# A change to a kernel

A Trainium2 kernel in raw Bass. Each change is traced through the code before it is run; then its result is given, and at the end why.

## The inputs

The reference program's inputs, by name, type and shape:

~~~text
L0_attn_hidden_states: float32 [1, 2048, 256]
L0_attn_q_w: float32 [256, 256]
L0_attn_q_b: float32 [256]
L0_attn_k_w: float32 [256, 256]
L0_attn_k_b: float32 [256]
L0_attn_v_w: float32 [256, 256]
L0_attn_v_b: float32 [256]
L0_attn_o_w: float32 [256, 256]
L0_attn_o_b: float32 [256]
L0_ffn_w_gate: float32 [256, 1024]
L0_ffn_w_up: float32 [256, 1024]
L0_ffn_w_down: float32 [1024, 256]
L1_attn_Wq: float32 [256, 2048]
L1_attn_bq: float32 [2048]
L1_attn_Wk: float32 [256, 2048]
L1_attn_bk: float32 [2048]
L1_attn_Wv: float32 [256, 2048]
L1_attn_bv: float32 [2048]
L1_attn_Wo: float32 [2048, 256]
L1_attn_bo: float32 [256]
L1_ffn_Wg: float32 [16, 256]
L1_ffn_W1: float32 [16, 176, 256]
L1_ffn_W3: float32 [16, 176, 256]
L1_ffn_W2: float32 [16, 256, 176]
L1_ffn_Ws1: float32 [352, 256]
L1_ffn_Ws3: float32 [352, 256]
L1_ffn_Ws2: float32 [256, 352]
~~~

## The kernel

This version passes the check below. Parts that the changes do not touch are left out, as marked.

~~~python
from contextlib import ExitStack
import concourse.bass as bass
from concourse import mybir
F32 = mybir.dt.float32
FR = mybir.dt.float32r
BF16 = mybir.dt.bfloat16
ALU = mybir.AluOpType
ACT = mybir.ActivationFunctionType
AX = mybir.AxisListType
P = 128
T = 2048
D = 256
KT = D // P
NT = T // P
CH = 512
NCH = T // CH
TC = CH // P
# ... lines 18 to 27 left out
NH = 16
HD = 128
QC = NH
SCALE = float(1.0 / (HD ** 0.5))
NEG = -1.0e30
FROM = 1
# ... lines 34 to 42 left out
SEMS = {
    "a": ("xn_rdy xT_ps xh_rdy xl_rdy q_ps kv_ps qs_rdy kvs_rdy vh_rdy vl_rdy rel_rdy mn_rdy ex_rdy "
          "f_rdy f_hi f_lo kva_ps kva_add gu_ps th_rdy s_rdy h_rdy ab_rdy win_rdy cnt_rdy hm_rdy "
# ... lines 46 to 52 stand in the diff
def build(nc, d, out):
    with ExitStack() as top:
        def sem(name):
            return top.enter_context(nc.semaphore(name))
        def sbuf(stack, name, shape, dt):
            return stack.enter_context(nc.sbuf_tensor(name, shape, dt))
        sems = {f"{k}_{s}": sem(f"{k}_{s}") for k, names in SEMS.items() for s in names}
        acc = sbuf(top, "acc", [P, NT, D], F32)
# ... lines 61 to 63 left out
        cb = sbuf(top, "cb", [P, NT, E + 1], F32)
        ps = top.enter_context(nc.psum_tensor("ps", [P, 8, CH], F32))
        mv = sbuf(top, "mv", [P, NT, 2], F32)
        rstd = sbuf(top, "rstd", [P, NT], F32)
# ... lines 68 to 72 left out
        with nc.Block() as block:
            @block.sync
            def _(sp):
                sp.dma_start(out[0].rearrange("(t p) d -> p t d", p=P), acc[:]).then_inc(stored, 16)
                sp.wait_ge(stored, 16)
def layer0(nc, top, d, acc, xTh, xTl, ident, ps, mv, rstd, sem, sems, sbuf):
    with ExitStack() as st:
# ... lines 80 to 92 left out
        with ExitStack() as s0:
            stg = sbuf(s0, "stg", [P, 2, STG], F32)
            bst = sbuf(s0, "bst", [P, NT, 6], F32)
            with nc.Block() as block:
                @block.sync
                def _(sp):
                    for h in range(4):
                        sp.dma_start(acc[:, 4 * h:4 * h + 4, :],
                                     d["x"][0, h * CH:(h + 1) * CH].rearrange("(t p) d -> p t d", p=P)).then_inc(x_in, 16)
                    for k in range(W0_COLS // STG):
                        if k >= 2:
                            sp.wait_ge(w_hi, k - 1)
                            sp.wait_ge(w_lo, k - 1)
                        sp.dma_start(stg[:, k % 2, :], d["w0"][:, k * STG:(k + 1) * STG]).then_inc(w_in[k % 2], 16)
                    sp.dma_start(ident[:], d["ident"]).then_inc(c_in, 16)
                    sp.dma_start(bd[:], d["bd"]).then_inc(c_in, 16)
                    sp.dma_start(bqc[:], d["bq0"]).then_inc(c_in, 16)
                    sp.dma_start(bkv[:], d["bkv0"].partition_broadcast(P)).then_inc(c_in, 16)
                    sp.dma_start(bo[:], d["bo0"].partition_broadcast(P)).then_inc(c_in, 16)
                    sp.wait_ge(c_in, 80)
# ... lines 113 to 120 left out
                def _(act):
                    act.wait_ge(sd_done, 1)
                    nc.scalar.activation(rstd[:], rstd[:], ACT.Sqrt).then_inc(sd_done, 1)
                    for k in range(W0_COLS // STG):
                        act.wait_ge(w_in[k % 2], 16 * (k // 2 + 1))
                        nc.scalar.activation(wh[:, k * STG:(k + 1) * STG], stg[:, k % 2, :], ACT.Copy).then_inc(w_hi, 1)
                @block.vector
                def _(dve):
                    dve.wait_ge(x_in, 64)
                    with dve.Fori(0, NT) as i:
                        nc.vector.bn_stats(bst[:, bass.ds(i, 1), :], acc[:, bass.ds(i, 1), :]).then_inc(st_done, 1)
                    dve.wait_ge(st_done, NT)
                    for i in range(NT):
                        nc.vector.bn_aggr(mv[:, i, :], bst[:, i, :]).then_inc(ag_done, 1)
                    dve.wait_ge(ag_done, NT)
                    nc.vector.tensor_scalar(rstd[:], mv[:, :, 1], 1e-5, None, ALU.add).then_inc(sd_done, 1)
                    dve.wait_ge(sd_done, 2)
                    nc.vector.reciprocal(rstd[:], rstd[:]).then_inc(rs_done, 1)
                    for k in range(W0_COLS // STG):
                        dve.wait_ge(w_hi, k + 1)
                        nc.vector.tensor_tensor(wl[:, k * STG:(k + 1) * STG], stg[:, k % 2, :],
                                                wh[:, k * STG:(k + 1) * STG].bitcast(F32), ALU.subtract).then_inc(w_lo, 1)
# ... lines 143 to 145 left out
def layer0_chunks(nc, d, acc, qfh, qfl, ident, ps, mv, rstd, wh, wl, bqc, bkv, kvacc, vh, vl, sems, sbuf):
    with ExitStack() as st:
# ... lines 148 to 150 left out
        qs = xn[:].rearrange("p t d -> p (t d)").rearrange("p (a b) -> p a b", a=KT)
# ... lines 152 to 178 left out
        with nc.Block() as block:
            @block.tensor
            def _(pe):
                with pe.Fori(0, NCH) as n:
# ... lines 183 to 209 left out
                    def gate_up(i):
                        bank = 2 + 2 * (i % 3)
# ... lines 212 to 260 left out
            def _(act):
                with act.Fori(0, NCH) as n:
# ... lines 263 to 278 left out
                    for s in range(2):
                        act.wait_ge(f_rdy, FROM + n * 2 + s + 1)
                        f, hi, lo = feature(s, n)
# ... lines 282 to 299 left out
            def _(pool):
                with pool.Fori(0, NCH) as n:
                    for s in range(2):
# ... lines 303 to 305 left out
                        f, hi, lo = feature(s, n)
# ... lines 307 to 309 left out
            def _(dve):
                with dve.Fori(0, NCH) as n:
# ... lines 312 to 338 left out
                    for i in range(NI0):
                        s = i // 4
                        u = n * NI0 + i
                        bank = 2 + 2 * (i % 3)
# ... lines 343 to 382 left out
def layer0_out(nc, acc, qfh, qfl, ps, mv, rstd, wh, wl, bo, bd, kvacc, sems, sbuf):
    with ExitStack() as st:
# ... lines 385 to 388 left out
        at = sbuf(st, "at", [P, KT, CH], F32)
# ... lines 390 to 394 left out
        with nc.Block() as block:
# ... lines 396 to 436 left out
            def _(dve):
# ... lines 438 to 464 left out
                dve.wait_ge(ag_rdy, FROM + NT)
                nc.vector.tensor_scalar(rstd[:], mv[:, :, 1], 1e-5, None, ALU.add).then_inc(sd, 1)
                dve.wait_ge(sd, FROM + 2)
                nc.vector.reciprocal(rstd[:], rstd[:]).then_inc(sd, 1)
def route(nc, d, acc, xTh, xTl, ident, cb, ps, mv, rstd, sem, sems, sbuf):
    G = 4
    with ExitStack() as st:
# ... lines 472 to 491 left out
        with nc.Block() as block:
            @block.sync
            def _(sp):
                sp.dma_start(wg[:], d["wg"]).then_inc(wg_in, 16)
                sp.dma_start(tie[:].rearrange("p a b -> p (a b)"), d["tie"].partition_broadcast(P)).then_inc(wg_in, 16)
                sp.dma_start(bo[:], d["bo1"].partition_broadcast(P)).then_inc(wg_in, 16)
# ... lines 498 to 519 left out
            def _(act):
                act.wait_ge(wg_in, FROM + 48)
                nc.scalar.activation(wgh[:], wg[:], ACT.Copy).then_inc(wg_hi, 1)
                with act.Fori(0, NCH) as n:
                    act.wait_ge(lg_ps, FROM + n)
                    act.wait_ge(xs_hi, FROM + n)
                    for kt in range(KT):
                        act.wait_ge(xT_ps, FROM + n * KT + kt + 1)
                        nc.scalar.activation(xch[:, kt, :], ps[:, kt, :], ACT.Copy).then_inc(xc_hi, 1)
# ... lines 529 to 531 left out
            def _(pool):
                pool.memset(cb[:, :, E:E + 1], 1.0)
                pool.wait_ge(wg_in, FROM + 48)
                with pool.Fori(0, NCH) as n:
                    pool.wait_ge(xn_rdy, FROM + n * TC + TC)
                    a = acc[:, bass.ds(n * TC, TC), :]
                    nc.gpsimd.tensor_tensor(a, a, bo[:].unsqueeze(1).broadcast_to([P, TC, D]), ALU.add).then_inc(bo_add, 1)
            @block.vector
            def _(dve):
                dve.wait_ge(wg_hi, FROM + 1)
                nc.vector.tensor_tensor(wgl[:], wg[:], wgh[:].bitcast(F32), ALU.subtract).then_inc(wg_lo, 1)
                with dve.Fori(0, NCH) as n:
                    dve.wait_ge(xT_ps, FROM + n * KT)
                    for j in range(TC):
                        t = n * TC + j
                        nc.vector.tensor_scalar(xn[:, j, :], acc[:, bass.ds(t, 1), :].rearrange("p a b -> p (a b)"),
                                                mv[:, bass.ds(t, 1), 0:1].rearrange("p a b -> p (a b)"), rstd[:, bass.ds(t, 1)],
                                                ALU.subtract, ALU.mult).then_inc(xn_rdy, 1)
                    dve.wait_ge(xs_lo, FROM + n)
                    for kt in range(KT):
                        dve.wait_ge(xc_hi, FROM + n * KT + kt + 1)
                        nc.vector.tensor_tensor(xcl[:, kt, :], ps[:, kt, :], xch[:, kt, :].bitcast(F32), ALU.subtract).then_inc(xc_lo, 1)
                    dve.wait_ge(xc_lo, FROM + n * KT + KT)
                    nc.vector.tensor_copy(xTl[:, :, bass.ds(n * CH, CH)], xcl[:].bitcast(F32)).then_inc(xs_lo, 1)
                    nc.vector.tensor_copy(xTh[:, :, bass.ds(n * CH, CH)], xch[:].bitcast(F32)).then_inc(xs_hi, 1)
# ... lines 557 to 563 left out
                    nc.vector.tensor_tensor(ex[:], lg, m1[:].unsqueeze(2).broadcast_to([P, TC, E]), ALU.subtract).then_inc(mx_rdy, 1)
                    dve.wait_ge(ex_rdy, FROM + n + 1)
                    step(2, nc.vector.tensor_reduce(m1[:], ex[:], AX.X, ALU.add))
                    step(3, nc.vector.reciprocal(m1[:], m1[:]))
                    step(4, nc.vector.tensor_tensor(sc[:], ex[:], m1[:].unsqueeze(2).broadcast_to([P, TC, E]), ALU.mult))
                    step(5, nc.vector.tensor_reduce(gm[:], sc[:].rearrange("p t (g e) -> p t g e", g=G), AX.X, ALU.max))
                    row = gm[:].unsqueeze(3).broadcast_to([P, TC, G, G])
                    col = gm[:].unsqueeze(2).broadcast_to([P, TC, G, G])
# ... lines 572 to 574 left out
                    step(7, nc.vector.tensor_tensor(c1, c1, tie[:, 0:G, 0:G].unsqueeze(1).broadcast_to([P, TC, G, G]), ALU.mult))
                    dve.wait_ge(c_rdy, FROM + 2 * n + 1)
                    step(8, nc.vector.tensor_tensor(c0, c0, c1, ALU.add))
                    step(9, nc.vector.tensor_reduce(keep[:], c0, AX.X, ALU.add))
                    step(10, nc.vector.tensor_scalar(keep[:], keep[:], 2.0, None, ALU.is_lt))
                    kb = keep[:].unsqueeze(3).broadcast_to([P, TC, G, E // G])
                    step(11, nc.vector.tensor_tensor(mk[:].rearrange("p t (g e) -> p t g e", g=G),
                                                     sc[:].rearrange("p t (g e) -> p t g e", g=G), kb, ALU.mult))
                    step(12, nc.vector.scalar_tensor_tensor(
                        mk[:].rearrange("p t (g e) -> p (t g) e", g=G), kb.rearrange("p t g e -> p (t g) e"), -1.0,
                        mk[:].rearrange("p t (g e) -> p (t g) e", g=G), ALU.add, ALU.add))
                    row = mk[:].unsqueeze(3).broadcast_to([P, TC, E, E])
                    col = mk[:].unsqueeze(2).broadcast_to([P, TC, E, E])
# ... lines 588 to 590 left out
                    step(14, nc.vector.tensor_tensor(e1, e1, tie[:].unsqueeze(1).broadcast_to([P, TC, E, E]), ALU.mult))
                    dve.wait_ge(c_rdy, FROM + 2 * n + 2)
                    step(15, nc.vector.tensor_tensor(e0, e0, e1, ALU.add))
                    step(16, nc.vector.tensor_reduce(rk[:], e0, AX.X, ALU.add))
                    nc.vector.scalar_tensor_tensor(cb[:, bass.ds(n * TC, TC), 0:E], rk[:], 4.0, sc[:], ALU.is_lt, ALU.mult)
def attention(nc, d, acc, xTh, xTl, ident, ps, sem, sems, sbuf):
    NP = (T * NH) // (NH * P)
    TILE = [NP - 1 - p for p in range(NP)]
    CK = [-(-(t + 1) // TC) for t in TILE]
# ... lines 600 to 602 left out
    NC, NPR = cumc[NP], cump[NP]
    TWO = sum(p == 2 for p in PR)
# ... lines 605 to 629 stand in the diff
        qs = sbuf(st, "qs", [P, T], F32)
        qTh = sbuf(st, "qTh", [P, T], FR)
        qTl = sbuf(st, "qTl", [P, T], FR)
        pr = sbuf(st, "pr", [P, 2, T], F32)
        pth = sbuf(st, "pth", [P, NT, 2, P], FR)
# ... lines 635 to 641 stand in the diff
        bh = sbuf(st, "bh", [P, 1], F32)
        cz = sbuf(st, "cz", [P, P], F32)
# ... lines 644 to 646 left out
        nb = sbuf(st, "nb", [P, 2], F32)
        rs = sbuf(st, "rs", [P, 2, 2], F32)
# ... lines 649 to 655 stand in the diff
            return min(CH, (TILE[p] + 1) * P - c * CH)
        def pair(p, q):
# ... lines 658 to 675 left out
        with nc.Block() as block:
            @block.sync
            def _(sp):
                sp.dma_start(kst[:], d["wkv1"][:, 0, :]).then_inc(k_in, 16)
                for k in range(KT):
                    sp.dma_start(pr[:, k, :], d["wq"][:, k * T:(k + 1) * T]).then_inc(wq_in, 16)
                sp.dma_start(bq[:], d["bq1"]).then_inc(b_in, 16)
                sp.dma_start(bk[:], d["bk1"]).then_inc(b_in, 16)
# ... lines 684 to 691 stand in the diff
                    sp.wait_ge(wo_lo, FROM + h)
                    sp.dma_start(ost[:], d["wo1"][:, bass.ds(h, 1), :].rearrange("p a b -> p (a b)")).then_inc(o_in, 16)
            @block.tensor
            def _(pe):
# ... lines 696 to 728 stand in the diff
                    i = TILE[p]
                    last = c == CK[p] - 1
                    for k, (a, b) in enumerate(PARTS):
                        m = nc.tensor.matmul(ps[:, c, 0:w], qT[a][:, i * P:(i + 1) * P], kT[b][:, c * CH:c * CH + w],
                                             start=k == 0, stop=k == 2 and not last)
                    if last:
                        m = nc.tensor.matmul(ps[:, c, w - P:w], idb[:], czb[:], start=False, stop=True)
                    if c % 2 == 0:
                        m.then_inc(s_ps, 1)
                def turn(p, k, h):
# ... lines 739 to 746 stand in the diff
                        m = nc.tensor.transpose(ps[:, 4 + n % 2, j * P:(j + 1) * P], pr[:, p % 2, t * P:(t + 1) * P], ident[:])
                    m.then_inc(T_ps, 1)
                def pv(m, k, h):
                    A = 2 * (m % NPA)
                    c = chunks(A)[k]
# ... lines 752 to 758 stand in the diff
                        n = 2 * P if t <= TILE[A + 1] else P
                        for e, (s, w) in enumerate(PARTS):
                            q = nc.tensor.matmul(ps[:, 6, 0:n], v2[:, t, s, :], pt[w][:, t, :, :].rearrange("p a b -> p (a b)")[:, 0:n],
                                                 start=k == 0 and j == 0 and e == 0,
                                                 stop=c == 0 and j == group(A, c) - 1 and e == 2, skip_group_check=True)
                    q.then_inc(pv_ps, 1)
                def project(m, h):
                    if m == 0:
                        pe.wait_ge(wo_hi, FROM + h + 1)
                        pe.wait_ge(wo_lo, FROM + h + 1)
# ... lines 769 to 774 left out
                def tile_scores(b, h):
                    for c in chunks(b):
                        if b == 0:
# ... lines 778 to 784 stand in the diff
                                pe.wait_ge(q_hi, FROM + 4 * h + b // TC + 1)
                                pe.wait_ge(q_lo, FROM + 4 * h + b // TC + 1)
                            pe.wait_ge(ex_rdy, FROM + h * NPR + pexp(b - 1, c))
                        qk(b, c)
# ... lines 789 to 795 stand in the diff
                        tile_scores(0, h + 1)
                    m, pvs = ready(i)
# ... lines 798 to 802 left out
                        turn(i, 1, h)
                    if i % 2 == 0 and len(pvs) > 1:
# ... lines 805 to 823 stand in the diff
                with pe.Fori(1, NH - 1) as h:
                    head(h, False, False)
                head(NH - 1, False, True)
                project(NPA - 1, NH - 1)
            @block.scalar
# ... lines 829 to 848 stand in the diff
                    c = chunks(p)[k]
                    n = cumc[p] + k
# ... lines 851 to 854 left out
                    nc.scalar.activation(pth[:, c * TC:c * TC + w, p % 2, :], ps[:, 4 + n % 2, 0:w * P].rearrange("p (t e) -> p t e", t=w),
                                         ACT.Copy).then_inc(pt_hi, 1)
                def exps(p, q, h, start=False):
# ... lines 858 to 866 left out
                    nc.scalar.activation(pr[:, p % 2, q * 2 * CH:q * 2 * CH + w],
                                         ps[:, 2 * q:2 * q + 2, :].rearrange("p a b -> p (a b)")[:, 0:w], ACT.Exp,
                                         bias=nb[:, p % 2:p % 2 + 1], scale=SCALE,
                                         accum_out=rs[:, p % 2, q:q + 1]).then_inc(ex_rdy, 1)
                def out_hi(m, h):
                    act.wait_ge(pv_ps, FROM + h * NPV + (cumv[m + 1] if m >= 0 else 0))
                    act.wait_ge(y_ps, FROM + h * NPA + m)
                    nc.scalar.activation(oTh[:], ps[:, 6, 0:2 * P], ACT.Copy).then_inc(o_hi, 1)
                def step(i, h, first, last):
                    if i + 1 < NP:
                        b, g = i + 1, h
                    else:
# ... lines 879 to 885 stand in the diff
                        hi(i, k, h)
                    if b or not last:
                        exps(b, PR[b] - 1, g)
                    for k in range(early, min(2, CK[i])):
# ... lines 890 to 899 stand in the diff
                        nc.scalar.activation(woh[:], ost[:], ACT.Copy).then_inc(wo_hi, 1)
                    if i in QAT:
                        q_split(h, QAT[i])
                    if i == 2 and not last:
                        wk_split(h + 1)
                    if i == QNEXT and not last:
                        q_split(h + 1, 0)
                for k in range(KT):
                    act.wait_ge(wq_in, FROM + 32)
                    nc.scalar.activation(wqh[:, k, :], pr[:, k, :], ACT.Copy).then_inc(wq_hi, 1)
                act.wait_ge(b_in, FROM + 48)
# ... lines 911 to 917 stand in the diff
                exps(0, 0, 0, True)
                for i in range(NP):
# ... lines 920 to 924 left out
                    step(i, NH - 1, False, True)
                out_hi(NPA - 1, NH - 1)
# ... lines 927 to 956 stand in the diff
                with pool.Fori(1, NH - 1) as h:
                    for i in range(NP):
# ... lines 959 to 961 left out
            @block.vector
            def _(dve):
# ... lines 964 to 974 stand in the diff
                        dve.wait_ge(k_hi, FROM + g * 4 + 4 - r)
                        s = slice(r * CH, (r + 1) * CH)
                        nc.vector.scalar_tensor_tensor(kTl[:, s], ps[:, bank, :], bh[:, 0:1], kTh[:, s].bitcast(F32),
                                                       ALU.add, ALU.subtract).then_inc(pj_rd, 1)
# ... lines 979 to 987 stand in the diff
                    nc.vector.tensor_tensor(qTl[:, c], qs[:, c], qTh[:, c].bitcast(F32), ALU.subtract).then_inc(q_lo, 1)
                def maximum(p, q, h):
                    dve.wait_ge(s_ps, FROM + h * NPR + cump[p] + PR[p] - q)
                    nc.vector.tensor_reduce(mx[:, p % 2, q:q + 1], ps[:, 2 * q:2 * q + 2, :].rearrange("p a b -> p (a b)")[:, 0:pair(p, q)],
                                            AX.X, ALU.max).then_inc(mx_s, 1)
                def bias(p, h):
                    dve.wait_ge(mx_s, FROM + h * NPR + cump[p + 1])
# ... lines 995 to 999 left out
                def lo(p, k, h):
# ... lines 1001 to 1005 left out
                    nc.vector.tensor_tensor(ptl[:, s, p % 2, :], ps[:, 4 + n % 2, 0:w * P].rearrange("p (t e) -> p t e", t=w),
                                            pth[:, s, p % 2, :].bitcast(F32), ALU.subtract).then_inc(pt_lo, 1)
                def row_sum(q, h):
                    dve.wait_ge(ex_rdy, FROM + h * NPR + cump[q + 1])
                    src = rs[:, q % 2, 0:1]
                    if PR[q] == 2:
                        nc.vector.tensor_tensor(src, src, rs[:, q % 2, 1:2], ALU.add).then_inc(rsum, 1)
                        dve.wait_ge(rsum, FROM + h * TWO + q + 1)
                    nc.vector.reciprocal(ri[:, q % 4:q % 4 + 1], src).then_inc(rs_rdy, 1)
                def out_lo(m, h):
                    dve.wait_ge(o_hi, FROM + h * NPA + m + 1)
                    nc.vector.tensor_tensor(oTl[:], ps[:, 6, 0:2 * P], oTh[:].bitcast(F32), ALU.subtract).then_inc(o_lo, 1)
                def add(f, h):
# ... lines 1019 to 1023 left out
                    nc.vector.scalar_tensor_tensor(acc[:, t, :], ps[:, 7, (f % 2) * D:(f % 2 + 1) * D], ri[:, q % 4:q % 4 + 1],
                                                   acc[:, t, :], ALU.mult, ALU.add).then_inc(y_add, 1)
                def tile_bias(b, h):
                    for q in range(PR[b] - 1, -1, -1):
                        maximum(b, q, h)
                    bias(b, h)
# ... lines 1030 to 1036 stand in the diff
                        tile_bias(i + 1, h)
                    elif not last:
                        tile_bias(0, h + 1)
# ... lines 1040 to 1049 stand in the diff
                    if i in QAT:
                        q_split(h, QAT[i])
                    if i == QNEXT and not last:
                        q_split(h + 1, 0)
                def head(h, first, last):
                    for i in range(NP):
                        step(i, h, first, last)
                for k in range(KT):
# ... lines 1058 to 1064 stand in the diff
                head(0, True, False)
                with dve.Fori(1, NH - 1) as h:
# ... lines 1067 to 1070 left out
                add(NP - 2, h)
                add(NP - 1, h)
def experts(nc, d, acc, xTh, xTl, ident, cb, ps, sem, sems, sbuf):
# ... lines 1074 to 1078 left out
    with ExitStack() as st:
# ... lines 1080 to 1092 left out
        with nc.Block() as block:
            @block.sync
            def _(sp):
                sp.dma_start(wst[:], d["wexp"][:, 0:GT, :]).then_inc(w_in, 16)
                with sp.Fori(1, NG) as g:
                    sp.wait_ge(w_hi, FROM + g * GT)
                    sp.wait_ge(w_lo, FROM + g * GT)
                    sp.dma_start(wst[:], d["wexp"][:, bass.ds(g * GT, GT), :]).then_inc(w_in, 16)
            @block.tensor
            def _(pe):
# ... lines 1103 to 1110 left out
                with pe.Fori(0, NG) as g:
                    def up(u):
# ... lines 1113 to 1120 left out
                        bank = 3 * (u % 2)
# ... lines 1122 to 1133 left out
                    def down(u):
# ... lines 1135 to 1138 left out
                        for t in range(TC):
                            for i, (a, b) in enumerate(PARTS):
                                m = nc.tensor.matmul(ps[:, 6 + t // 2, (t % 2) * D:(t % 2 + 1) * D],
                                                     hp[a][:, u % RING, t * P:(t + 1) * P], w[b][:, k, W2:W2 + D],
                                                     start=k == 0 and i == 0 and t % 2 == 0, stop=k == GT - 1 and i == 2,
                                                     skip_group_check=True)
# ... lines 1145 to 1151 left out
            def _(act):
                for n in range(NCH):
                    act.wait_ge(cT_ps, FROM + n + 1)
                    nc.scalar.activation(cTh[:, n * CH:(n + 1) * CH], ps[:, 0, :], ACT.Copy).then_inc(ct_hi, 1)
                with act.Fori(0, NG) as g:
                    act.wait_ge(w_in, FROM + 16 * g + 16)
                    for k in range(GT):
                        act.wait_ge(y_ps, FROM + g * U)
                        nc.scalar.activation(wh[:, k, :], wst[:, k, :], ACT.Copy).then_inc(w_hi, 1)
                    def split(u):
# ... lines 1162 to 1164 left out
                        nc.scalar.activation(hh[:, u % RING, :], h32[:, u % 3, :], ACT.Copy).then_inc(h_hi, 1)
# ... lines 1166 to 1173 left out
            def _(pool):
                with pool.Fori(0, NG) as g:
                    for u in range(U):
                        pool.wait_ge(h_hi, FROM + g * U + u + 1)
                        nc.gpsimd.tensor_tensor(hl[:, u % RING, :], h32[:, u % 3, :], hh[:, u % RING, :].bitcast(F32),
                                                ALU.subtract).then_inc(h_lo, 1)
            @block.vector
            def _(dve):
                nc.vector.memset(cT32[:], 0.0).then_inc(cp, 1)
                dve.wait_ge(cp, FROM + 1)
                for n in range(NCH):
# ... lines 1185 to 1188 left out
                    nc.vector.tensor_tensor(cTl[:, n * CH:(n + 1) * CH], ps[:, 0, :], cTh[:, n * CH:(n + 1) * CH].bitcast(F32),
                                            ALU.subtract).then_inc(ct_lo, 1)
                with dve.Fori(0, NG) as g:
                    for k in range(GT):
                        dve.wait_ge(w_hi, FROM + g * GT + k + 1)
                        nc.vector.tensor_tensor(wl[:, k, :], wst[:, k, :], wh[:, k, :].bitcast(F32), ALU.subtract).then_inc(w_lo, 1)
                    for u in range(U):
                        n = g * U + u
                        ch, k = divmod(u, GT)
                        bank = 3 * (u % 2)
# ... lines 1199 to 1201 left out
                        nc.vector.scalar_tensor_tensor(t, t, 1.0, ps[:, bank, :], ALU.add, ALU.mult).then_inc(s_rdy, 1)
# ... lines 1203 to 1205 left out
                        nc.vector.scalar_tensor_tensor(h, t, 0.5, ps[:, bank + 1, :], ALU.mult, ALU.mult).then_inc(h_rdy, 1)
# ... lines 1207 to 1209 left out
                        def add(chunk):
# ... lines 1211 to 1219 left out
def kernel(**inputs):
# ... lines 1221 to 1233 left out
    wk = rows(g["L1_attn_Wk"]).reshape(P, KT, NH, HD).transpose(0, 2, 1, 3)
    wv = rows(g["L1_attn_Wv"]).reshape(P, KT, NH, HD).transpose(0, 2, 1, 3)
# ... lines 1236 to 1238 left out
    wq = rows(g["L1_attn_Wq"]).reshape(P, -1)
# ... lines 1240 to 1270 left out
~~~

## The check

Each version is built for the chip and then run in the instruction-level simulator with its race detector on. The run must end, and the outputs must be finite and agree with the reference within bounds. A version can fail by a data race, a semaphore race, a deadlock, NaN or inf, wrong values, a read of memory that it has not written, or a refusal by the build. The simulator fills memory that was never written with NaN and refuses most reads of bytes that still belong to an earlier tile.

## Change 1, to the kernel above

~~~diff
--- before.py
+++ after.py
@@ -46,7 +46,7 @@
           "hs_hi hs_lo y_ps y_add").split(),
     "b": "kz_rdy kz_hi kz_lo nd_ps den_rdy rec_rdy at_rdy at_hi at_lo o_ps o_add ob_add bs_rdy ag_rdy sd".split(),
     "r": "wg_in wg_hi wg_lo xn_rdy xT_ps xc_hi xc_lo xs_hi xs_lo lg_ps mx_rdy ex_rdy v_rdy c_rdy bo_add".split(),
-    "t": ("wq_in wq_hi wq_lo k_in o_in wk_hi wk_lo wo_hi wo_lo xq_rdy pj_ps q_rdy q_hi q_lo k_hi pj_rd v_hi v_lo s_ps mx_s "
+    "t": ("wq_in wq_hi wq_lo k_in o_in wk_hi wk_lo wo_hi wo_lo xq_rdy pj_ps q_a q_rdy q_hi q_lo k_hi pj_rd v_a v_hi v_lo s_ps mx_s "
           "nb_rdy ex_rdy rsum rs_rdy T_ps pt_hi pt_lo pv_ps o_hi o_lo y_ps y_add b_in b_bf bk_rdy bv_rdy").split(),
     "e": ("cp cT_ps ct_hi ct_lo w_in w_hi w_lo g_ps u_ps c_ps th_rdy s_rdy h_rdy hc_rdy h_hi h_lo y_ps y_add").split(),
 }
@@ -605,25 +605,30 @@
     NPA = NP // 2
     cumv = [sum(CK[0:2 * m:2]) for m in range(NPA + 1)]
     NPV = cumv[NPA]
-    UNITS = [("k", 3, 3), ("v", 3, 3), ("q", 0, 3), ("k", 2, 3), ("q", 1, 3), ("v", 2, 2),
-             ("q", 2, 3), ("k", 1, 2), ("q", 3, 3), ("v", 1, 2), ("k", 0, 1), ("v", 0, 4)]
+    UNITS = [("k", 3, 3), ("v", 7, 3), ("q", 0, 3), ("v", 6, 3), ("k", 2, 3), ("q", 1, 3), ("v", 5, 2), ("q", 2, 3),
+             ("v", 4, 2), ("q", 3, 3), ("q", 4, 2), ("q", 5, 3), ("k", 1, 2), ("q", 6, 3), ("v", 3, 2), ("q", 7, 3),
+             ("v", 2, 1), ("k", 0, 1), ("v", 1, 4), ("v", 0, 5)]
     UN = len(UNITS)
-    AT = {4: 0, 5: 1, 6: 2, 7: 3, 8: 4, 9: 5, 10: 6, 11: 7, 12: 8, 13: 9, 14: 10}
+    OWN = 2
+    MID = {4: 0, 5: 1, 6: 3, 7: 4, 8: 6, 9: 8, 10: 10, 11: 12, 12: 14, 13: 16, 14: 17}
+    END = {5: 2, 7: 5, 8: 7, 9: 9, 10: 11, 11: 13, 12: 15}
     QAT = {1: 1, 3: 2, 5: 3}
     QNEXT = 13
     QN = [sum(u[0] == "q" for u in UNITS[:k]) for k in range(UN + 1)]
     KN = [sum(u[0] != "q" for u in UNITS[:k]) for k in range(UN + 1)]
-    WKV = 2 * KT * HD
+    KV, VN, NQ = KN[UN], NT // 2, QC // 2
+    WK = KT * HD
     with ExitStack() as st:
         wqh = sbuf(st, "wqh", [P, KT, QC * HD], FR)
         wql = sbuf(st, "wql", [P, KT, QC * HD], FR)
-        wkh = sbuf(st, "wkh", [P, WKV], FR)
-        wkl = sbuf(st, "wkl", [P, WKV], FR)
+        wkh = sbuf(st, "wkh", [P, WK], FR)
+        wkl = sbuf(st, "wkl", [P, WK], FR)
+        wv = sbuf(st, "wv", [P, KT, 2, HD], FR)
         woh = sbuf(st, "woh", [P, D], FR)
         wol = sbuf(st, "wol", [P, D], FR)
-        kst = sbuf(st, "kst", [P, WKV + HD], F32)
+        kst = sbuf(st, "kst", [P, 2 * WK + HD], F32)
         ost = sbuf(st, "ost", [P, D], F32)
-        xq = sbuf(st, "xq", [P, 2, KT, P], FR)
+        xq = sbuf(st, "xq", [P, KT, 2, P], FR)
         kTh = sbuf(st, "kTh", [P, T], FR)
         kTl = sbuf(st, "kTl", [P, T], FR)
         v2 = sbuf(st, "v2", [P, NT, 2, HD], FR)
@@ -635,7 +640,7 @@
         ptl = sbuf(st, "ptl", [P, NT, 2, P], FR)
         oTh = sbuf(st, "oTh", [P, 2 * P], FR)
         oTl = sbuf(st, "oTl", [P, 2 * P], FR)
-        vs = sbuf(st, "vs", [P, CH], F32)
+        vs = sbuf(st, "vs", [P, 2, 2 * HD], F32)
         bvb = sbuf(st, "bvb", [P, HD], F32)
         bq = sbuf(st, "bq", [P, QC], F32)
         bk = sbuf(st, "bk", [P, NH], F32)
@@ -649,7 +654,7 @@
         ri = sbuf(st, "ri", [P, 4], F32)
         wq, wk, wo, x = (wqh, wql), (wkh, wkl), (woh, wol), (xTh, xTl)
         kT, qT, oT, pt = (kTh, kTl), (qTh, qTl), (oTh, oTl), (pth, ptl)
-        (wq_in, wq_hi, wq_lo, k_in, o_in, wk_hi, wk_lo, wo_hi, wo_lo, xq_rdy, pj_ps, q_rdy, q_hi, q_lo, k_hi, pj_rd, v_hi, v_lo,
+        (wq_in, wq_hi, wq_lo, k_in, o_in, wk_hi, wk_lo, wo_hi, wo_lo, xq_rdy, pj_ps, q_a, q_rdy, q_hi, q_lo, k_hi, pj_rd, v_a, v_hi, v_lo,
          s_ps, mx_s, nb_rdy, ex_rdy, rsum, rs_rdy, T_ps, pt_hi, pt_lo, pv_ps, o_hi, o_lo, y_ps, y_add, b_in,
          b_bf, bk_rdy, bv_rdy) = [sems["t_" + s] for s in SEMS["t"]]
         def scores(p, c):
@@ -684,8 +689,8 @@
                 sp.dma_start(cz[:], d["causal"]).then_inc(b_in, 16)
                 sp.dma_start(ost[:], d["wo1"][:, 0, :]).then_inc(o_in, 16)
                 with sp.Fori(1, NH) as h:
-                    sp.wait_ge(wk_hi, FROM + h)
-                    sp.wait_ge(wk_lo, FROM + h)
+                    sp.wait_ge(wk_hi, FROM + 2 * h)
+                    sp.wait_ge(wk_lo, FROM + 2 * h)
                     sp.wait_ge(bv_rdy, FROM + h)
                     sp.dma_start(kst[:], d["wkv1"][:, bass.ds(h, 1), :].rearrange("p a b -> p (a b)")).then_inc(k_in, 16)
                     sp.wait_ge(wo_hi, FROM + h)
@@ -696,33 +701,37 @@
                 def unit(k, g):
                     kind, r, bank = UNITS[k]
                     if k == 0:
-                        pe.wait_ge(wk_hi, FROM + g + 1)
-                        pe.wait_ge(wk_lo, FROM + g + 1)
+                        pe.wait_ge(wk_hi, FROM + 2 * g + 2)
+                        pe.wait_ge(wk_lo, FROM + 2 * g + 2)
                     if kind == "q" and r == 0:
                         pe.wait_ge(xq_rdy, FROM + 2 * g + 2)
                     for e in range(k - 1, -1, -1):
                         if UNITS[e][2] == bank:
                             if UNITS[e][0] == "q":
-                                pe.wait_ge(q_rdy, FROM + 4 * g + QN[e] + 1)
+                                pe.wait_ge(q_rdy, FROM + NQ * g + QN[e] + 1)
                             else:
-                                pe.wait_ge(pj_rd, FROM + 8 * g + KN[e] + 1)
+                                pe.wait_ge(pj_rd, FROM + KV * g + KN[e] + 1)
                             break
-                    for j in range(1 if kind == "k" else TC):
+                    if kind == "k":
                         n = 0
                         for kt in range(KT):
                             for a, b in PARTS:
+                                m = nc.tensor.matmul(ps[:, bank, :], wk[a][:, kt * HD:(kt + 1) * HD], x[b][:, kt, r * CH:(r + 1) * CH],
+                                                     start=n == 0, stop=n == 5)
+                                n += 1
+                    else:
+                        for j in range(2):
+                            c = 2 * r + j
+                            for kt in range(KT):
                                 if kind == "q":
-                                    c = r * TC + j
-                                    l, rr = wq[a][:, kt, c * HD:(c + 1) * HD], xq[:, b, kt, :]
-                                elif kind == "k":
-                                    l, rr = wk[a][:, kt * HD:(kt + 1) * HD], x[b][:, kt, r * CH:(r + 1) * CH]
+                                    hi, lo = [wq[a][:, kt, c * HD:(c + 1) * HD] for a in range(2)]
+                                    both, one = xq[:, kt, :, :].rearrange("p a b -> p (a b)"), xq[:, kt, 0, :]
                                 else:
-                                    t = r * TC + j
-                                    l = x[a][:, kt, t * P:(t + 1) * P]
-                                    rr = wk[b][:, (KT + kt) * HD:(KT + kt + 1) * HD]
-                                o = ps[:, bank, :] if kind == "k" else ps[:, bank, j * P:(j + 1) * P]
-                                m = nc.tensor.matmul(o, l, rr, start=n == 0, stop=n == 5)
-                                n += 1
+                                    hi, lo = [x[a][:, kt, c * P:(c + 1) * P] for a in range(2)]
+                                    both, one = wv[:, kt, :, :].rearrange("p a b -> p (a b)"), wv[:, kt, 0, :]
+                                o = 2 * P * j
+                                nc.tensor.matmul(ps[:, bank, o:o + 2 * P], hi, both, start=kt == 0, stop=False, skip_group_check=True)
+                                m = nc.tensor.matmul(ps[:, bank, o:o + P], lo, one, start=False, stop=kt == KT - 1, skip_group_check=True)
                     m.then_inc(pj_ps, 1)
                 def qk(p, c):
                     w = scores(p, c)
@@ -739,8 +748,8 @@
                     c = chunks(p)[k]
                     n = cumc[p] + k
                     pe.wait_ge(pt_lo, FROM + h * NC + n - 1)
-                    if n == 0:
-                        pe.wait_ge(pj_rd, FROM + 8 * h + 8)
+                    if n < OWN:
+                        pe.wait_ge(pj_rd, FROM + KV * h + KV - OWN + n + 1)
                     pe.wait_ge(ex_rdy, FROM + h * NPR + pexp(p, c))
                     for j in range(group(p, c)):
                         t = c * TC + j
@@ -752,7 +761,7 @@
                     if k == 0:
                         pe.wait_ge(o_lo, FROM + h * NPA + m)
                     if m == 0:
-                        pe.wait_ge(v_lo, FROM + 4 * h + 4 - c)
+                        pe.wait_ge(v_lo, FROM + VN * h + VN - 2 * c)
                     pe.wait_ge(pt_lo, FROM + h * NC + (cumc[A + 1] if m >= 0 else cumc[A + 1] - NC) + k + 1)
                     for j in range(group(A, c)):
                         t = c * TC + j
@@ -778,7 +787,7 @@
                             if c == CK[0] - 1:
                                 pe.wait_ge(q_hi, FROM + 4 * h + 1)
                                 pe.wait_ge(q_lo, FROM + 4 * h + 1)
-                            pe.wait_ge(pj_rd, FROM + 8 * h + (6 if c > 1 else 7))
+                            pe.wait_ge(pj_rd, FROM + KV * h + KV - OWN)
                             pe.wait_ge(ex_rdy, FROM + h * NPR)
                         else:
                             if b % TC == 0 and c == CK[b] - 1:
@@ -789,7 +798,8 @@
                 def step(i, h, first, last):
                     if i == 0:
                         pe.wait_ge(pt_lo, FROM + h * NC)
-                        unit(UN - 1, h)
+                        for k in range(UN - OWN, UN):
+                            unit(k, h)
                     if i + 1 < NP:
                         tile_scores(i + 1, h)
                     elif not last:
@@ -805,19 +815,21 @@
                         pv(m, pvs[1], h)
                     if f is not None:
                         project(f, h)
-                    if i in AT and not last:
-                        unit(AT[i], h + 1)
+                    if i in MID and not last:
+                        unit(MID[i], h + 1)
                     for k in range(2, CK[i]):
                         turn(i, k, h)
                     if i % 2:
                         for k in pvs:
                             pv(m, k, h)
+                    if i in END and not last:
+                        unit(END[i], h + 1)
                 def head(h, first, last):
                     for i in range(NP):
                         step(i, h, first, last)
                 pe.wait_ge(wq_lo, FROM + KT)
                 pe.wait_ge(b_bf, FROM + 2)
-                for k in range(UN - 1):
+                for k in range(UN - OWN):
                     unit(k, 0)
                 tile_scores(0, 0)
                 head(0, True, False)
@@ -829,20 +841,27 @@
             def _(act):
                 def unit_hi(k, g):
                     kind, r, bank = UNITS[k]
+                    if kind == "q":
+                        act.wait_ge(pj_ps, FROM + g * UN + k + 1)
+                        act.wait_ge(q_lo, FROM + 4 * g)
+                        for c in (2 * r, 2 * r + 1):
+                            nc.scalar.activation(qs[:].rearrange("p (t c) -> p c t", c=QC)[:, c, :], ps[:, bank, (c % 2) * 2 * P:(c % 2) * 2 * P + P],
+                                                 ACT.Identity, bias=bq[:, c:c + 1]).then_inc(q_a, 1)
                     if kind == "k":
                         act.wait_ge(pj_ps, FROM + g * UN + k + 1)
                         nc.scalar.activation(kTh[:, r * CH:(r + 1) * CH], ps[:, bank, :], ACT.Identity, bias=bh[:, 0:1]).then_inc(k_hi, 1)
                     if kind == "v":
-                        act.wait_ge(pj_rd, FROM + 8 * g + KN[k] + 1)
-                        nc.scalar.activation(v2[:, r * TC:(r + 1) * TC, 0, :], vs[:].rearrange("p (t e) -> p t e", t=TC),
+                        act.wait_ge(pj_rd, FROM + KV * g + KN[k] + 1)
+                        nc.scalar.activation(v2[:, 2 * r:2 * r + 2, 0, :], vs[:, r % 2, :].rearrange("p (t e) -> p t e", t=2),
                                              ACT.Copy).then_inc(v_hi, 1)
                 def q_split(g, n):
-                    act.wait_ge(q_rdy, FROM + 4 * g + 4)
+                    act.wait_ge(q_rdy, FROM + NQ * g + NQ)
                     c = slice((3 - n) * CH, (4 - n) * CH)
                     nc.scalar.activation(qTh[:, c], qs[:, c], ACT.Copy).then_inc(q_hi, 1)
                 def wk_split(g):
                     act.wait_ge(k_in, FROM + 16 * g + 16)
-                    nc.scalar.activation(wkh[:], kst[:, 0:WKV], ACT.Copy).then_inc(wk_hi, 1)
+                    nc.scalar.activation(wkh[:], kst[:, 0:WK], ACT.Copy).then_inc(wk_hi, 1)
+                    nc.scalar.activation(wv[:, :, 0, :], kst[:, WK:2 * WK].rearrange("p (k e) -> p k e", k=KT), ACT.Copy).then_inc(wk_hi, 1)
                     nc.scalar.activation(bh[:, 0:1], bk[:, bass.ds(g, 1)], ACT.Copy).then_inc(bk_rdy, 1)
                     act.wait_ge(bk_rdy, FROM + g + 1)
                 def hi(p, k, h):
@@ -879,7 +898,8 @@
                         b, g = 0, h + 1
                     early = 1 if i % 2 == 0 else 2
                     if i == 0:
-                        unit_hi(UN - 1, h)
+                        for k in range(UN - OWN, UN):
+                            unit_hi(k, h)
                     if done(i, first) is not None:
                         out_hi(done(i, first), h)
                     for k in range(min(early, CK[i])):
@@ -890,10 +910,12 @@
                         hi(i, k, h)
                     if PR[b] == 2 and (b or not last):
                         exps(b, 0, g)
-                    if i in AT and not last:
-                        unit_hi(AT[i], h + 1)
+                    if i in MID and not last:
+                        unit_hi(MID[i], h + 1)
                     for k in range(2, CK[i]):
                         hi(i, k, h)
+                    if i in END and not last:
+                        unit_hi(END[i], h + 1)
                     if i == 2:
                         act.wait_ge(y_ps, FROM + h * NPA)
                         act.wait_ge(o_in, FROM + 16 * h + 16)
@@ -911,7 +933,7 @@
                 nc.scalar.activation(czb[:], cz[:], ACT.Copy).then_inc(b_bf, 1)
                 nc.scalar.activation(idb[:], ident[:], ACT.Copy).then_inc(b_bf, 1)
                 wk_split(0)
-                for k in range(UN - 1):
+                for k in range(UN - OWN):
                     unit_hi(k, 0)
                 q_split(0, 0)
                 exps(0, 1, 0, True)
@@ -927,30 +949,34 @@
             @block.gpsimd
             def _(pool):
                 def wk_split(g):
-                    pool.wait_ge(wk_hi, FROM + g + 1)
-                    pool.wait_ge(pj_rd, FROM + 8 * g)
-                    nc.gpsimd.tensor_tensor(wkl[:], kst[:, 0:WKV], wkh[:].bitcast(F32), ALU.subtract).then_inc(wk_lo, 1)
-                    nc.gpsimd.tensor_copy(bvb[:], kst[:, WKV:WKV + HD]).then_inc(bv_rdy, 1)
+                    pool.wait_ge(wk_hi, FROM + 2 * g + 2)
+                    pool.wait_ge(pj_rd, FROM + KV * g)
+                    nc.gpsimd.tensor_tensor(wkl[:], kst[:, 0:WK], wkh[:].bitcast(F32), ALU.subtract).then_inc(wk_lo, 1)
+                    nc.gpsimd.tensor_tensor(wv[:, :, 1, :], kst[:, WK:2 * WK].rearrange("p (k e) -> p k e", k=KT),
+                                            wv[:, :, 0, :].bitcast(F32), ALU.subtract).then_inc(wk_lo, 1)
+                    nc.gpsimd.tensor_copy(bvb[:], kst[:, 2 * WK:]).then_inc(bv_rdy, 1)
                     for b in range(2):
-                        nc.gpsimd.tensor_copy(xq[:, b, :, :], x[b][:, :, bass.ds(g * P, P)].bitcast(F32)).then_inc(xq_rdy, 1)
+                        nc.gpsimd.tensor_copy(xq[:, :, b, :], x[b][:, :, bass.ds(g * P, P)].bitcast(F32)).then_inc(xq_rdy, 1)
                 def unit_lo(k, g):
                     kind, r, bank = UNITS[k]
                     if kind == "v":
-                        pool.wait_ge(v_hi, FROM + 4 * g + 4 - r)
-                        nc.gpsimd.tensor_tensor(v2[:, r * TC:(r + 1) * TC, 1, :], vs[:].rearrange("p (t e) -> p t e", t=TC),
-                                                v2[:, r * TC:(r + 1) * TC, 0, :].bitcast(F32), ALU.subtract).then_inc(v_lo, 1)
+                        pool.wait_ge(v_hi, FROM + VN * g + VN - r)
+                        nc.gpsimd.tensor_tensor(v2[:, 2 * r:2 * r + 2, 1, :], vs[:, r % 2, :].rearrange("p (t e) -> p t e", t=2),
+                                                v2[:, 2 * r:2 * r + 2, 0, :].bitcast(F32), ALU.subtract).then_inc(v_lo, 1)
                 def step(i, h, last):
                     if i == 0:
-                        unit_lo(UN - 1, h)
+                        for k in range(UN - OWN, UN):
+                            unit_lo(k, h)
                     if i == 2:
                         pool.wait_ge(wo_hi, FROM + h + 1)
                         nc.gpsimd.tensor_tensor(wol[:], ost[:], woh[:].bitcast(F32), ALU.subtract).then_inc(wo_lo, 1)
                     if i == 2 and not last:
                         wk_split(h + 1)
-                    if i in AT and not last:
-                        unit_lo(AT[i], h + 1)
+                    for at in (MID, END):
+                        if i in at and not last:
+                            unit_lo(at[i], h + 1)
                 wk_split(0)
-                for k in range(UN - 1):
+                for k in range(UN - OWN):
                     unit_lo(k, 0)
                 for i in range(NP):
                     step(i, 0, False)
@@ -964,11 +990,9 @@
                 def unit_lo(k, g):
                     kind, r, bank = UNITS[k]
                     if kind == "q":
-                        dve.wait_ge(pj_ps, FROM + g * UN + k + 1)
-                        dve.wait_ge(q_lo, FROM + 4 * g)
-                        nc.vector.tensor_tensor(qs[:].rearrange("p (t c) -> p c t", c=QC)[:, r * TC:(r + 1) * TC, :],
-                                                ps[:, bank, :].rearrange("p (c t) -> p c t", c=TC),
-                                                bq[:, r * TC:(r + 1) * TC].unsqueeze(2).broadcast_to([P, TC, P]),
+                        dve.wait_ge(q_a, FROM + QC * g + 2 * r + 2)
+                        q = qs[:].rearrange("p (t c) -> p c t", c=QC)[:, 2 * r:2 * r + 2, :]
+                        nc.vector.tensor_tensor(q, q, ps[:, bank, :].rearrange("p (c s t) -> p c s t", c=2, s=2)[:, :, 1, :],
                                                 ALU.add).then_inc(q_rdy, 1)
                         return
                     if kind == "k":
@@ -979,9 +1003,12 @@
                     else:
                         dve.wait_ge(pj_ps, FROM + g * UN + k + 1)
                         dve.wait_ge(bv_rdy, FROM + g + 1)
-                        dve.wait_ge(v_lo, FROM + g * 4 + 3 - r)
-                        nc.vector.tensor_tensor(vs[:].rearrange("p (t e) -> p t e", t=TC), ps[:, bank, :].rearrange("p (t e) -> p t e", t=TC),
-                                                bvb[:].unsqueeze(1).broadcast_to([P, TC, HD]), ALU.add).then_inc(pj_rd, 1)
+                        dve.wait_ge(v_lo, FROM + VN * g + max(VN - r - 2, 0))
+                        v = vs[:, r % 2, :].rearrange("p (t e) -> p t e", t=2)
+                        o = ps[:, bank, :].rearrange("p (t s e) -> p t s e", t=2, s=2)
+                        nc.vector.tensor_tensor(v, o[:, :, 0, :], bvb[:].unsqueeze(1).broadcast_to([P, 2, HD]), ALU.add).then_inc(v_a, 1)
+                        dve.wait_ge(v_a, FROM + VN * g + VN - r)
+                        nc.vector.tensor_tensor(v, v, o[:, :, 1, :], ALU.add).then_inc(pj_rd, 1)
                 def q_split(g, n):
                     c = slice((3 - n) * CH, (4 - n) * CH)
                     dve.wait_ge(q_hi, FROM + 4 * g + n + 1)
@@ -1030,7 +1057,8 @@
                 def step(i, h, first, last):
                     m = done(i, first)
                     if i == 0:
-                        unit_lo(UN - 1, h)
+                        for k in range(UN - OWN, UN):
+                            unit_lo(k, h)
                     if m is not None:
                         out_lo(m, h)
                     if i + 1 < NP:
@@ -1040,10 +1068,12 @@
                     for k in range(min(2, CK[i])):
                         lo(i, k, h)
                     row_sum(i, h)
-                    if i in AT and not last:
-                        unit_lo(AT[i], h + 1)
+                    if i in MID and not last:
+                        unit_lo(MID[i], h + 1)
                     for k in range(2, CK[i]):
                         lo(i, k, h)
+                    if i in END and not last:
+                        unit_lo(END[i], h + 1)
                     if m is not None:
                         add(2 * m, h)
                         add(2 * m + 1, h)
@@ -1058,7 +1088,7 @@
                     dve.wait_ge(wq_hi, FROM + k + 1)
                     nc.vector.tensor_tensor(wql[:, k, :], pr[:, k, :], wqh[:, k, :].bitcast(F32), ALU.subtract).then_inc(wq_lo, 1)
                 dve.wait_ge(b_in, FROM + 48)
-                for k in range(UN - 1):
+                for k in range(UN - OWN):
                     unit_lo(k, 0)
                 q_split(0, 0)
                 tile_bias(0, 0)
~~~

### Trace

1. Hunks in the diff's order.
- SEMS["t"]: adds `q_a`, `v_a`.
- UNITS: 12 to 20 entries. Schedule `AT` becomes `MID` and `END`, with OWN=2, KV, VN, NQ. `QAT` and `QNEXT` are unchanged.
- Buffers: wkh/wkl halved, `wv` added, `xq` re-ordered, `vs` now [P, 2, 256].
- Sync: wk_hi and wk_lo counts doubled.
- PE `unit`: two 256-column groups per bank for q and v. `turn`, `pv`, `tile_scores`: new counts. `step`: units 18, 19 at i=0, then MID, then END.
- ACT: q units gain Identity reads of PSUM and a q_lo wait; wk_split writes wv.
- Pool: splits wv, fills xq, splits v2.
- DVE: q waits on q_a; v is added in two steps through v_a.

2. Constants. The k and v entries of UNITS number 4+8, so KV=12; VN=8; NQ=8; UN=20. The last two units are v1 in bank 4 and v0 in bank 5, so KN[18]=10=KV-OWN. MID and END in step order give 0; 1,2; 3; 4,5; 6,7; 8,9; 10,11; 12,13; 14,15; 16; 17. Every unit appears once and in order.

3. Space. wkh and wkl lose 256 words each and wv adds 2·2·128=512 words. kst stays 640 words, and vs stays 512. Growth is nil, so no space refusal follows.

4. PSUM written bits. For q or v, j=0: `hi, both` with start at kt=0 writes columns 0–255, then `lo, one` adds onto 0–127, where the bits are set. kt=1 adds to both. j=1 starts at column 256 and clears the whole bank's bits, as the Trainium skill's PSUM page says of the first matmul flag. Could that harm j=0? Its sums are complete and only bits are cleared, so the data stays. The product is hi·hi + lo·hi in the first half and hi·lo in the second; the readers add both halves. The values are right.

5. New operands. ACT reads `ps[:, bank, (c % 2) * 2 * P:...+P]` and writes qs with step 16, 128 elements each way. DVE's view `"p (c s t) -> p c s t"` at s=1 is [P,2,128], matching `q`, with one PSUM input. The v additions likewise take one PSUM input each. Pool touches only SBUF. All are legal.

6. vs reuse. r=7 and r=6 wait v_lo at 8g; r=5 waits 8g+1, meaning v7, the former user of slot 1, is split; r=0 waits 8g+6, meaning r=2 is split. The in-place second add waits `v_a` at 8-r, its own first add. `pv` for m=0 needs r ≥ 2c and waits 8-2c. This place holds.

7. Banks 4 and 5. `turn` n=0 waits pj_rd 12h+11 (v1 read out), n=1 waits 12h+12 (v0 read out); units 18 and 19 follow `pe.wait_ge(pt_lo, FROM + h * NC)`. Ordered.

8. wv overwritten at step 2 for head h+1: could units 18 and 19 still be reading? ACT's own `unit_hi` at step 0 waits pj_rd 12h+12 before it gets to step 2, so those matmuls are finished. Pool's wv, wkl, bvb and xq writes follow pj_rd at 12g; the q units precede unit 17 on PE, whose matmuls complete in order. Closed.

9. The prologue, g=0, k=0..17. For q units ACT waits `q_lo` at FROM+0, already met. PE's bank-3 reuse waits q_rdy or pj_rd of the previous user, and each engine takes the units in the same order. q0..q7 give q_a 2..16 and q_rdy 1..8. `q_split(0, 0)` then runs: q_hi=FROM+1, q_lo=FROM+1. The prologue ends.

10. The new ACT wait in the steady state. Quoted: `act.wait_ge(q_lo, FROM + 4 * g)` in the q arm of `unit_hi`. It protects qs until head g-1 has been split four times. When does the fourth split happen? `QAT = {1: 1, 3: 2, 5: 3}`: n=1 at step 1, n=2 at step 3, n=3 at step 5 of head h. The first q unit is UNITS[2]=("q", 0, 3), and `END = {5: 2, ...}` puts it also at step 5, with g=h+1. The order inside step 5 decides.

11. ACT's step, as printed: `if i in MID`, then `for k in range(2, CK[i])`, then `if i in END and not last: unit_hi(END[i], h + 1)`, then the i == 2 part, and only then `if i in QAT: q_split(h, QAT[i])`. So at head 0, step 5, ACT waits q_lo ≥ FROM+4 before it issues its n=3 split.

12. Can q_lo get there otherwise? Its only printed increment is DVE's `tensor_tensor(qTl[:, c], ...).then_inc(q_lo, 1)`, one per q_split. By then n=0, 1, 2 have run: q_lo=FROM+3. The fourth needs DVE's `dve.wait_ge(q_hi, FROM + 4 * g + n + 1)` = FROM+4, and q_hi is raised by ACT's q_split n=3, which stands behind the blocked wait. ACT thus waits for something that only its own later instruction can start.

13. DVE from its side: in step 5 it reaches `unit_lo(2, 1)` before its own q_split and waits `q_a` at FROM+16·1+2; q_a is FROM+16 and ACT issues the next only after the blocked wait. DVE is therefore also stuck ahead of its fourth split. PE does not help: unit 2 raises pj_ps only, not q_lo. The engines' streams are in order, so no reordering breaks the ring.

14. Does an earlier step rescue it? Head 0 is unrolled with last=False, so step 5 is met. All three semaphore counts grow from the same FROM base, and the other printed waits (q_hi at 4h+1 for the scores) rely on it. The left-out body lines cannot add a q_split without spoiling the exact counts 4h+n+1.

15. Remaining places. v2 and kT rewrites follow PE units placed after the uses: k2 at step 7 after tile 7's scores at step 6, k1 at step 11 after tile 11's at step 10. Before tile 0 of the next head, the scores wait q_hi/q_lo at 4h+1, which follows q_rdy of all eight q units and so frees bank 3. Whether the left-out `ready` schedule moves `pv` cannot be seen and is not relied on.

16. Weighing. Prologue arithmetic, space, operands and bank ordering show no fault that would come first. The ACT wait on q_lo at head 0, step 5 cannot be met on any schedule, since the fourth split sits behind it on ACT, and DVE is held behind q_a. The forecast is a hang in the first attention head, after the earlier layers and the prologue have run.

Verdict before the run: it deadlocks (chance of passing: 4 in 100).

### Result

The version deadlocked.

~~~text
DeadlockException: Deadlock detected!
simulate(): machine quiescent with 30 timeline(s) still parked — deadlock:
  core 0 I-1784: parked on SemWait { wait: SyncWait { sync_type: semaphore, id: 167, ant_name: Some("t_wo_hi"), wait_mode: sem_ge_reg, wait_value: None, wait_reg: Some("SP_tmp_1775") }, receive_overhead_ns: 0 }
  core 0 I-2422: parked on SemWait { wait: SyncWait { sync_type: semaphore, id: 172, ant_name: Some("t_q_rdy"), wait_mode: sem_ge_imm, wait_value: Some(10), wait_reg: None }, receive_overhead_ns: 29 }
  core 0 I-4896: parked on SemWait { wait: SyncWait { sync_type: semaphore, id: 174, ant_name: Some("t_q_lo"), wait_mode: sem_ge_imm, wait_value: Some(5), wait_reg: None }, receive_overhead_ns: 8 }
[cut]
~~~

## Trying a fix

Steps 10 to 13 found this. `t_q_lo` at 5 is their ACT wait, FROM+4; `t_q_rdy` at 10 is PE's unit 3 waiting behind unit 2. The message is cut. The fourth split must precede step 5's `END`; moving its `QAT` key serves ACT and DVE together.

~~~diff
--- before.py
+++ after.py
@@ -613,5 +613,5 @@
     MID = {4: 0, 5: 1, 6: 3, 7: 4, 8: 6, 9: 8, 10: 10, 11: 12, 12: 14, 13: 16, 14: 17}
     END = {5: 2, 7: 5, 8: 7, 9: 9, 10: 11, 11: 13, 12: 15}
-    QAT = {1: 1, 3: 2, 5: 3}
+    QAT = {1: 1, 3: 2, 4: 3}
     QNEXT = 13
     QN = [sum(u[0] == "q" for u in UNITS[:k]) for k in range(UN + 1)]
~~~

Both engines now make split n=3 at the end of step 4, so `q_lo` reaches FROM+4g before the first q unit. The split rewrites columns of tiles 0 to 3, last read by the previous head's scores. Counts and space are unchanged. The remaining risk is a later fault that the hang hid, such as the left-out `ready` order against the finer v rewrites; the printed placements look safe. Chance of passing: 84 in 100.

The patched version passed the check.

The run confirms that the ring is gone and that no other fault shows in the check; the patched version was not run on a chip. The patch cures the fault: the fourth split now stands one step earlier on both engines. "Must precede step 5's `END`" holds only while `END` keeps unit 2 there. Taking `QAT` before `END` on both ACT and DVE would also break the ring; that was not run. The forecast's `ready` remark rests on left-out lines and is a guess.

## Why change 1 failed

Rule, from the code with the message: a wait cannot be met by an increment that depends on a later instruction of the same stream. Before the change, `QAT` was the same, but `AT` held the first q unit at step 6, after the fourth split; the wait on `q_lo` then stood on DVE. A chip would hang as well: the Trainium skill calls the ScalarE and VectorE queues strict FIFO and lists unsatisfiable semaphore waits as a cause of hangs. Not run there.

The trace in hindsight. The forecast was right, by the right cause; steps 10 to 13 decided it. Step 15 holds on bank 3: the last unit there is 15, `("q", 7, 3)`, and the q_hi/q_lo wait follows the `q_rdy` of all eight q units. Step 14 infers what left-out lines could not contain, and the `q_lo` line of the message supports it. Step 15 leaves the left-out `ready` open, and the deadlock does not test it; the patched version's pass shows no fault there. The trace did not predict the `t_q_rdy` wait, which follows from the same ring.

To carry over. When work that waits on a semaphore is moved to another step of a software pipeline, or gains such a wait, follow the last increment that the wait needs back through every engine that leads to it. Check that none of those instructions stands, in its own stream, behind this wait or behind another wait that depends on it, within the same step too.
